# A change to a kernel

A Trainium2 kernel in raw Bass for eight cores. Each change is traced through the code before it is run; then its result is given, and at the end why.

## The inputs

From the reference program:

~~~python
kernel_name = 'mk_recurrent_d1_jaxref_1024_739be9'
~~~

The reference program's inputs, by name, type and shape, before any split over the cores:

~~~text
L0_attn_x: float32 [16, 4096, 1024]
L0_attn_time_decay: float32 [1024]
L0_attn_time_first: float32 [1024]
L0_attn_time_mix_k: float32 [1, 1, 1024]
L0_attn_time_mix_v: float32 [1, 1, 1024]
L0_attn_time_mix_r: float32 [1, 1, 1024]
L0_attn_Wk: float32 [1024, 1024]
L0_attn_Wv: float32 [1024, 1024]
L0_attn_Wr: float32 [1024, 1024]
L0_attn_Wo: float32 [1024, 1024]
L0_ffn_W_fc: float32 [4096, 1024]
L0_ffn_b_fc: float32 [4096]
L0_ffn_A_fc: float32 [16, 1024]
L0_ffn_B_fc: float32 [4096, 16]
L0_ffn_W_proj: float32 [1024, 4096]
L0_ffn_b_proj: float32 [1024]
L0_ffn_A_proj: float32 [16, 4096]
L0_ffn_B_proj: float32 [1024, 16]
~~~

## The kernel

This version passes the check below. Parts that the changes do not touch are left out, as marked.

~~~python
import numpy as np
import ml_dtypes
import concourse.bass as bass
import concourse.mybir as mybir
from concourse.bass_utils import run_bass_kernel_spmd
from contextlib import ExitStack
F32 = mybir.dt.float32
BF16 = mybir.dt.bfloat16
AF = mybir.ActivationFunctionType
ALU = mybir.AluOpType
AX = mybir.AxisListType
BF = ml_dtypes.bfloat16
C = 1024
CB = 8
FF = 4096
FB = 32
R = 16
TC = 512
NCH = 16
NCORE = 8
ROWS = 2 * 4096
XW = TC + 2
NSLAB = 56
RING = 8
MAGIC = 12582912.0
CAP = float(2 ** 40)
A_LEN = 50
def use_mid(i):
    return A_LEN * i + (8 if i == 0 else 0)
def use_r(i, db):
    return A_LEN * i + db + (0 if i == 0 else 1)
def use_fc(i, fb):
    return A_LEN * i + 9 + fb
def use_mid2(i):
    return A_LEN * i + 41
def use_pj(i, g):
    return A_LEN * i + 42 + g
def slab_r(i, db):
    return NSLAB * i + db
def slab_fc(i, fb):
    return NSLAB * i + 8 + 6 * (fb // 4) + fb % 4 + (2 if i == 0 else 0)
def slab_k(i, db):
    return NSLAB * i + 8 + 6 * db + (0 if i == 0 else 4)
def slab_v(i, db):
    return slab_k(i, db) + 1
def is_cast(n):
    if n < NSLAB:
        return n < 8 or (n - 8) % 6 < 2
    return n < NSLAB + 8 or (n < 2 * NSLAB and (n - NSLAB - 8) % 6 >= 4)
def is_rounded(n):
    return n < NSLAB and not is_cast(n)
def is_kept(n):
    return is_rounded(n) or (n >= NSLAB and is_cast(n))
def landed(n):
    return 16 * sum(1 for m in range(n % RING, n + 1, RING)
                    if is_cast(m) == is_cast(n) and not is_rounded(m))
def kept(n):
    return 16 * sum(1 for m in range(n % RING, n, RING) if is_kept(m))
FC_REST = [fb for fb in range(FB) if fb % 4]
FC_AT = [24 + fb // 4 if fb % 4 == 0 else FC_REST.index(fb) for fb in range(FB)]
PJ_AT = [16, 17, 18, 19] + list(range(16)) + list(range(20, 32))
def build_nc():
    nc = bass.Bass("TRN2", target_bir_lowering=False,
                   dynamic_dma_scratch_size=2048)
    def din(name, shape, dt=F32):
        return nc.dram_tensor(name, shape, dt, kind="ExternalInput").ap()
    xd = din("xd", [ROWS, C])
    y = nc.dram_tensor("y", [ROWS, C], F32, kind="ExternalOutput").ap()
# ... lines 69 to 77 left out
    def scratch(name, shape):
        return nc.dram_tensor(name, shape, BF16, kind="Internal").ap()
    wk_s = scratch("wk_s", [C, C]); wv_s = scratch("wv_s", [C, C])
    wr_s = scratch("wr_s", [C, C]); wfc_s = scratch("wfc_s", [FF, C])
    with ExitStack() as ctx:
        def sb(name, shape, dt=F32):
            return ctx.enter_context(nc.sbuf_tensor(name, shape, dt))
# ... lines 85 to 88 left out
        with nc.sbuf_tensor("first", [128, 2048], F32) as staged:
# ... lines 90 to 119 left out
        with nc.sbuf_tensor("stg", [128, 32 * 1024], F32) as staged:
# ... lines 121 to 129 left out
        def place(n, count=1):
            return stg[:, n * 1024:(n + count) * 1024]
# ... lines 132 to 136 left out
        PA = ctx.enter_context(nc.psum_tensor("PA", [128, 2048], F32))
        PK = ctx.enter_context(nc.psum_tensor("PK", [128, 1024], F32))
        PV = ctx.enter_context(nc.psum_tensor("PV", [128, 1024], F32))
        def sem(name):
            return ctx.enter_context(nc.semaphore("sem_" + name))
        pe_small = sem("pe_small"); pe_T = sem("pe_T")
        pe_mid = sem("pe_mid"); pe_w = sem("pe_w"); pe_fc = sem("pe_fc")
        pe_mid2 = sem("pe_mid2"); pe_pj = sem("pe_pj"); pe_o = sem("pe_o")
        a_A = sem("a_A"); a_T = sem("a_T"); a_ew = sem("a_ew"); a_q = sem("a_q"); a_fq = sem("a_fq")
        a_lv = sem("a_lv"); a_rs = sem("a_rs")
        a_a = sem("a_a"); a_b = sem("a_b"); a_e = sem("a_e")
        a_ln = sem("a_ln"); a_rd = sem("a_rd")
        v_const = sem("v_const"); v_vw = sem("v_vw")
        v_pm = sem("v_pm"); v_pmx = sem("v_pmx"); v_am = sem("v_am"); v_sc = sem("v_sc")
        v_scale = sem("v_scale"); v_inv = sem("v_inv"); v_qd = sem("v_qd")
        v_fq = sem("v_fq"); v_tr = sem("v_tr"); v_q1 = sem("v_q1"); v_bs = sem("v_bs")
# ... lines 153 to 172 left out
        N_SMALL = 5
        ALONE = (3, 7, 11, 15)
        MOVED = {41: 1, 42: -1}
        def bank_a(n):
            if n >= A_LEN:
                n += MOVED.get(n % A_LEN, 0)
            return PA[:, (n % 4) * 512:(n % 4 + 1) * 512]
        def bank_k(db):
            return PK[:, (db % 2) * 512:(db % 2 + 1) * 512]
        def bank_v(db):
            return PV[:, (db % 2) * 512:(db % 2 + 1) * 512]
        def bank_t(tb):
            return bank_k(tb).bitcast(BF16)
        def slot(n):
            return ring[:, (n % RING) * 1024:(n % RING + 1) * 1024]
# ... lines 188 to 193 left out
        with nc.Block() as block:
            @block.tensor
            def _(e):
                def open_a(n):
                    if n >= A_LEN and n % A_LEN in (41, 42, 45):
                        e.wait_ge(a_A, n - 3 + {41: 1, 42: -1, 45: 1}[n % A_LEN])
                    elif n >= 4:
                        e.wait_ge(a_A, n - 3)
                    return bank_a(n)
                def slab(n):
                    if is_rounded(n):
                        e.wait_ge(v_fq, 4 * ((n - 8) // 6) + (n - 8) % 6 - 1)
                    else:
                        e.wait_ge((q_cs if is_cast(n) else q_sl)[n % RING], landed(n))
                    return slot(n)
                def turn(c, tb):
                    e.wait_ge(v_xn, 4 * c + tb + 1)
                    if tb >= 2:
                        e.wait_ge(a_T, 4 * c + tb - 1)
                    elif c > 0:
                        e.wait_ge(v_e1, 8 * (c - 1) + 7 + tb)
                    for cb in range(CB):
                        t = e.transpose(bank_t(tb)[:, cb * 128:(cb + 1) * 128],
                                        xnn[:, tb * 1024 + cb * 128:
                                            tb * 1024 + (cb + 1) * 128], s_eyeb[:, :])
                    t.then_inc(pe_T, 1)
                def product(dst, w, rhs, width, off, done):
                    for cb in range(CB):
                        o = cb * width + off
                        t = e.matmul(dst, w[:, cb * 128:(cb + 1) * 128],
                                     rhs[:, o:o + 512], start=(cb == 0), stop=(cb == 7))
                    t.then_inc(done, 1)
                def middle(i):
                    p = open_a(use_mid(i))
                    for cb in range(CB):
                        if i > 0 and cb == 0:
                            e.wait_ge(a_T, 4 * (i + 1))
                        o = cb * XW + 2
                        t = e.matmul(p, afc[:, cb * 128:(cb + 1) * 128],
                                     xn_ct[:, o:o + 512], start=(cb == 0), stop=(cb == 7))
                    t.then_inc(pe_mid, 1)
                def receive(i):
                    e.wait_ge(v_mr, 8 * (i + 1))
                    for db in range(8):
                        p = open_a(use_r(i, db))
                        product(p, slab(slab_r(i, db)), xr, 512, 0, pe_w)
                def key_value(i, db):
                    if db == 0:
                        e.wait_ge(v_mv, 8 * (i + 1))
                    if i == 0 and db == 1:
                        e.wait_ge(v_scale, 1)
                    if db >= 2 or i > 0:
                        e.wait_ge(v_e1, 8 * i + db - 1)
                    product(bank_k(db), slab(slab_k(i, db)), xk, 512, 0, pe_w)
                    if db >= 2:
                        e.wait_ge(v_bv, 8 * i + db - 1)
                    elif i > 0:
                        e.wait_ge(v_sg, 8 * (i - 1) + 7 + db)
                    product(bank_v(db), slab(slab_v(i, db)), xv, 512, 0, pe_w)
                def expand(i, db):
                    for fb in range(4 * db, 4 * db + 4):
                        p = open_a(use_fc(i, fb))
                        w = slab(slab_fc(i, fb))
                        for cb in range(CB):
                            o = cb * XW + 2
                            t = e.matmul(p, w[:, cb * 128:(cb + 1) * 128],
                                         xn_ct[:, o:o + 512], start=(cb == 0), stop=False)
                        t.then_inc(pe_w, 1)
                    if db == 0:
                        e.wait_ge(a_A, use_mid(i) + 1)
                    for j in range(4):
                        t = e.matmul(bank_a(use_fc(i, 4 * db + j)),
                                     bfc[32 * j:32 * j + 32, db * 128:(db + 1) * 128],
                                     mid[32 * j:32 * j + 32, :], start=False, stop=True,
                                     tile_position=(32 * j, 0))
                    t.then_inc(pe_fc, 1)
                def project(i, g):
                    tb, half = g // 2, g % 2
                    p = open_a(use_pj(i, g))
                    for fb in range(FB):
                        if g == 0 and fb >= 28:
                            e.wait_ge(a_A, use_fc(i, fb) + 1)
                        o = fb * 1024 + half * 512
                        e.matmul(p, h[:, fb * 512 + tb * 128:fb * 512 + (tb + 1) * 128],
                                 wpj[:, o:o + 512], start=(fb == 0), stop=False)
                def project_end(i, g):
                    tb, half = g // 2, g % 2
                    if g == 0:
                        e.wait_ge(a_A, use_mid2(i) + 1)
                        if i == 0:
                            e.wait_ge(q_hml, 16 * 3)
                    e.matmul(bank_a(use_pj(i, g)), mid2[:, tb * 128:(tb + 1) * 128],
                             bpj[:, half * 512:(half + 1) * 512],
                             start=False, stop=True).then_inc(pe_pj, 1)
                def project_first():
                    for g in range(3):
                        open_a(use_pj(0, g))
                    for fb in range(FB):
                        if fb % 2 == 0:
                            e.wait_ge(v_qd, fb // 2 + 1)
                        for g in range(3):
                            tb, half = g // 2, g % 2
                            o = fb * 1024 + half * 512
                            e.matmul(bank_a(use_pj(0, g)),
                                     h[:, fb * 512 + tb * 128:fb * 512 + (tb + 1) * 128],
                                     wpj[:, o:o + 512], start=(fb == 0), stop=False)
                def magnitude(m):
                    if m == 1:
                        e.wait_ge(v_e1, 8)
                        e.wait_ge(v_bv, 8)
                    e.wait_ge(v_pmx, m + 1)
                    e.transpose(PK[0:1, 512:640], am[:, 0:1], s_eyef[:, :]
                                ).then_inc(pe_small, 1)
                    e.wait_ge(v_am, m + 1)
                    e.matmul(PV[:, 512:513], s_ones[:, :], am[0:1, 1:2],
                             start=True, stop=True).then_inc(pe_small, 1)
                def middle2(i):
                    p = open_a(use_mid2(i))
                    if i == 0:
                        e.wait_ge(a_A, use_fc(i, FB - 1) + 1)
                    for fb in range(FB):
                        j = fb % 4
                        t = e.matmul(p[32 * j:32 * j + 32, :], apj[:, fb * 32:(fb + 1) * 32],
                                     h[:, fb * 512:(fb + 1) * 512],
                                     start=(fb < 4), stop=(fb >= FB - 4),
                                     tile_position=(0, 32 * j))
                    t.then_inc(pe_mid2, 1)
                def output(i, g):
                    tb, half = g // 2, g % 2
                    if g == 0:
                        if i == 0:
                            e.wait_ge(q_wo, 16 * 8)
                        e.wait_ge(v_rw, 8 * (i + 1))
                    else:
                        if g >= 2:
                            e.wait_ge(v_sg, 8 * i + g - 1)
                    for cb in range(CB):
                        o = cb * 512 + tb * 128
                        wo_at = cb * 1024 + half * 512
                        t = e.matmul(bank_v(g), sr[:, o:o + 128], wo[:, wo_at:wo_at + 512],
                                     start=(cb == 0), stop=(cb == 7))
                    t.then_inc(pe_o, 1)
                e.wait_ge(q_small, 16 * N_SMALL)
                for tb in range(4):
                    turn(0, tb)
                receive(0)
                e.wait_ge(q_a, 16 * 10)
                middle(0)
                key_value(0, 0)
                magnitude(0)
                expand(0, 0)
                for db in range(1, 8):
                    key_value(0, db)
                    expand(0, db)
                middle2(0)
                for tb in range(4):
                    turn(1, tb)
                magnitude(1)
                project_first()
                for g in range(3):
                    project_end(0, g)
                project(0, 3)
                for g in range(3):
                    output(0, g)
                project_end(0, 3)
                output(0, 3)
                for g in range(4, 8):
                    project(0, g)
                    project_end(0, g)
                    output(0, g)
                for i in range(1, NCH):
                    middle(i)
                    receive(i)
                    for db in range(8):
                        expand(i, db)
                        key_value(i, db)
                    project(i, 0)
                    if i + 1 < NCH:
                        turn(i + 1, 0)
# ... lines 373 to 387 left out
            def _(e):
                def tokens(c, tb):
                    if c == 0 and tb >= 2:
                        return first[:, (tb - 2) * 1024:(tb - 1) * 1024]
                    return xld[:, tb % 2 * 1024:(tb % 2 + 1) * 1024]
                def stats(c, tb):
                    m = 4 * c + tb
                    s = tb % 2
                    e.wait_ge(q_x[s], 16 * (m // 2 + 1))
                    if c > 0:
                        e.wait_ge(v_ag, m - 3)
                    for half in range(2):
                        e.bn_stats(st[:, tb * 12 + half * 6:tb * 12 + half * 6 + 6],
                                   tokens(c, tb)[:, half * 512:half * 512 + 512]
                                   ).then_inc(v_st, 1)
                    if c > 0:
                        e.wait_ge(v_xn, m - 3)
                        e.wait_ge(a_lv, 2 * c - 2 + tb // 2 + 1)
                    e.wait_ge(v_st, 2 * m + 2)
                    e.bn_aggr(mv[:, 2 * tb:2 * tb + 2], st[:, tb * 12:tb * 12 + 12]
                              ).then_inc(v_ag, 1)
                def normalise(c, tb):
                    m = 4 * c + tb
                    e.wait_ge(a_rs, 2 * c + tb // 2 + 1)
                    e.wait_ge(v_ag, m + 1)
                    if c == 1:
                        e.wait_ge(v_fq, 6)
                    elif c > 1:
                        e.wait_ge(pe_T, m - 3)
                    e.tensor_scalar(xnn[:, tb * 1024:(tb + 1) * 1024],
                                    tokens(c, tb),
                                    mv[:, 2 * tb:2 * tb + 1], rs[:, tb:tb + 1],
                                    ALU.subtract, ALU.mult).then_inc(v_xn, 1)
                def previous(c):
                    if c % 8 == 0:
                        e.memset(xn3[:, :, 1:2], 0.0).then_inc(v_pv, 1)
                    else:
                        e.wait_ge(v_mv, 8 * c)
                        e.tensor_copy(xn3[:, :, 1:2], xn3[:, :, 513:514]
                                      ).then_inc(v_pv, 1)
                def mix(c, cb):
# ... lines 429 to 432 left out
                    if cb == 0:
                        e.wait_ge(a_T, 4 * (c + 1))
                        e.wait_ge(v_pv, c + 1)
                        if c > 0:
# ... lines 437 to 502 left out
                def wkv_tail(i, db):
                    k = 8 * i + db
                    e.wait_ge(a_rd, k + 1)
                    e.wait_ge(v_num, k + 1)
                    e.tensor_tensor(num[:, :], num[:, :], den[:, :], ALU.mult
                                    ).then_inc(v_t1, 1)
                    e.wait_ge(v_t1, k + 1)
                    e.wait_ge(a_A, use_r(i, db) + 1)
                    e.tensor_tensor(sr[:, db * 512:(db + 1) * 512], num[:, :],
                                    sr[:, db * 512:(db + 1) * 512], ALU.mult
                                    ).then_inc(v_rw, 1)
                def final(i, g):
                    n = 8 * i + g
                    s, gs = n % 3, g % 2
                    gate = gt[:, gs * 512:(gs + 1) * 512]
                    rest = xres[:, s * 512:(s + 1) * 512]
                    e.wait_ge(a_A, use_pj(i, g) + 1)
                    e.wait_ge(pe_o, n + 1)
                    e.tensor_tensor(gate, gate, bank_v(g), ALU.mult).then_inc(v_sg, 1)
                    e.wait_ge(v_sg, n + 1)
                    e.wait_ge(q_xr[s], 16 * (n // 3 + 1))
                    e.tensor_tensor(rest, rest, gate, ALU.add).then_inc(v_y, 1)
# ... lines 525 to 534 left out
                def largest(s, at, count):
                    e.tensor_reduce(pm[:, s:s + 1], place(at, count), AX.X, ALU.max,
                                    apply_absolute_value=True).then_inc(v_pm, 1)
                def largest_fc(s):
                    e.wait_ge(q_stg[s], 16)
                    largest(s, 4 * s, 4)
                def largest_proj(s):
                    e.wait_ge(q_pj[s - 1], 16)
                    if s == 1:
                        largest(13 + s, 4, 2)
                    else:
                        largest(13 + s, 3 * s, 3)
                def largest_transit(t):
                    e.wait_ge(q_tr, 16 * (t + 1))
                    e.tensor_reduce(pm[:, 8 + t:9 + t], transit, AX.X, ALU.max,
                                    apply_absolute_value=True).then_inc(v_tr, 1)
                def scale(m):
                    if m == 0:
                        e.wait_ge(v_pm, 8)
                        e.tensor_reduce(am[:, 0:1], pm[:, 0:8], AX.X, ALU.max
                                        ).then_inc(v_pmx, 1)
                    else:
                        e.wait_ge(v_pm, 15)
                        e.wait_ge(v_tr, 6)
                        e.wait_ge(pe_small, 2)
                        e.tensor_reduce(am[:, 0:1], pm[:, 8:21], AX.X, ALU.max
                                        ).then_inc(v_pmx, 1)
                    e.wait_ge(pe_small, 2 * m + 1)
                    e.tensor_reduce(am[0:1, 1:2], PK[0:1, 512:640], AX.X, ALU.max
                                    ).then_inc(v_am, 1)
                    e.wait_ge(pe_small, 2 * m + 2)
                    e.tensor_scalar(scl[:, 3 * m:3 * m + 1], PV[:, 512:513], 1.0 / 127.0,
                                    None, ALU.mult).then_inc(v_scale, 1)
                    e.wait_ge(v_scale, m + 1)
                    e.reciprocal(scl[:, 3 * m + 1:3 * m + 2], scl[:, 3 * m:3 * m + 1]
                                 ).then_inc(v_inv, 1)
                    e.wait_ge(v_inv, m + 1)
                    e.tensor_scalar(scl[:, 3 * m + 2:3 * m + 3],
                                    scl[:, 3 * m + 1:3 * m + 2], 2.0, None, ALU.mult
                                    ).then_inc(v_sc, 1)
                def round_fc(fb):
                    n = slab_fc(0, fb)
                    e.wait_ge(a_fq, fb + 1)
                    e.wait_ge(pe_w, n - RING + 1)
                    if kept(n) > 0:
                        e.wait_ge(q_st[n % RING], kept(n))
                    e.tensor_scalar(slot(n), place(FC_AT[fb]), MAGIC, 127.0,
                                    ALU.subtract, ALU.min).then_inc(v_fq, 1)
                def round_proj(j):
                    if 10 <= j < 15:
                        e.wait_ge(q_rr[j - 10], 16)
                    if j in ALONE:
                        e.tensor_scalar(pairs[j], pairs[j], scl[:, 4:5], MAGIC,
                                        ALU.mult, ALU.add).then_inc(v_q1, 1)
                        e.wait_ge(v_q1, ALONE.index(j) + 1)
                    else:
                        e.wait_ge(a_q, j + 1 - sum(1 for a in ALONE if a < j))
                    if j > 0:
                        e.wait_ge(v_qd, j)
                    e.tensor_scalar(wpj[:, j * 2048:(j + 1) * 2048],
                                    first[:, :] if j == 0 else pairs[j], MAGIC, 127.0,
                                    ALU.subtract, ALU.min).then_inc(v_qd, 1)
                def split_bias():
                    e.wait_ge(v_sc, 2)
                    e.tensor_scalar(bt[:, :], vec[:, 72:80], scl[:, 4:5], None, ALU.mult
                                    ).then_inc(v_bs, 1)
                    for n in range(3):
                        part = bh[:, 8 * n:8 * n + 8]
                        e.wait_ge(v_bs, 2 * n + 1)
                        e.tensor_copy(part, bt[:, :]).then_inc(v_bs, 1)
                        if n < 2:
                            e.wait_ge(v_bs, 2 * n + 2)
                            e.tensor_tensor(bt[:, :], bt[:, :], part, ALU.subtract
                                            ).then_inc(v_bs, 1)
                largest_fc(1)
                for cb in range(CB):
                    mix(0, cb)
                for s in (2, 3, 4, 5, 6, 7, 0):
                    largest_fc(s)
                scale(0)
                e.memset(car[:, :], 0.0).then_inc(v_car, 1)
                for s in range(8):
                    wkv_front(0, s)
                    if s == 0:
                        for fb in range(4):
                            round_fc(fb)
                    if s > 0:
                        wkv_tail(0, s - 1)
                    wkv_back(0, s)
                    if s == 3:
                        normalise(1, 0)
                        normalise(1, 1)
                        previous(1)
                    if s == 6:
                        normalise(1, 2)
                        normalise(1, 3)
                    if s < 7:
                        for fb in range(4 * s + 4, 4 * s + 8):
                            round_fc(fb)
                    if s < 6:
                        largest_transit(s)
                    if s >= 2:
                        largest_proj(s - 1)
                    if s == 1:
                        stats(1, 0)
                        stats(1, 1)
                    if s == 4:
                        stats(1, 2)
                        stats(1, 3)
                wkv_tail(0, 7)
                largest_proj(7)
                scale(1)
                split_bias()
                for j in range(16):
                    round_proj(j)
                for g in range(8):
                    final(0, g)
                    if 1 <= g <= 4:
                        mix(1, 2 * g - 2)
                        mix(1, 2 * g - 1)
                for i in range(1, NCH):
                    ahead = i + 1 < NCH
                    if i % 8 == 0:
                        e.wait_ge(v_co, 8 * i)
                        e.memset(car[:, :], 0.0).then_inc(v_car, 1)
                    if ahead:
                        stats(i + 1, 0)
                        stats(i + 1, 1)
                    for db in range(8):
                        wkv_front(i, db)
                        if db > 0:
                            wkv_tail(i, db - 1)
                        wkv_back(i, db)
                        if ahead:
                            if db == 1:
                                normalise(i + 1, 0)
                                normalise(i + 1, 1)
                                previous(i + 1)
                            if db == 3:
                                stats(i + 1, 2)
                                stats(i + 1, 3)
                            if db == 5:
                                normalise(i + 1, 2)
                                normalise(i + 1, 3)
                    wkv_tail(i, 7)
                    for g in range(8):
                        final(i, g)
                        if ahead and 1 <= g <= 4:
                            mix(i + 1, 2 * g - 2)
                            mix(i + 1, 2 * g - 1)
            @block.scalar
            def _(e):
                def deviation(c, pair):
                    lo = 2 * pair
                    e.wait_ge(v_ag, 4 * c + lo + 2)
                    if c > 0:
                        e.wait_ge(v_xn, 4 * (c - 1) + lo + 2)
                    e.activation(out=rs[:, lo:lo + 2],
                                 in_=mv3[:, lo:lo + 2, 1:2].rearrange("p t one -> p (t one)"),
                                 func=AF.Ln, bias=cst[:, 0:1]).then_inc(a_lv, 1)
                    e.wait_ge(a_lv, 2 * c + pair + 1)
                    e.activation(out=rs[:, lo:lo + 2], in_=rs[:, lo:lo + 2], func=AF.Exp,
                                 scale=-0.5).then_inc(a_rs, 1)
                def turned(c, tb):
                    e.wait_ge(pe_T, 4 * c + tb + 1)
                    if tb == 0 and c > 0:
                        e.wait_ge(pe_fc, 8 * c)
                        e.wait_ge(v_pv, c + 1)
                    e.copy(xn3[:, :, 2 + tb * 128:2 + (tb + 1) * 128],
                           bank_t(tb).rearrange("p (cb t) -> p cb t", t=128)
                           ).then_inc(a_T, 1)
                def inverse(i, db):
                    k = 8 * i + db
                    e.wait_ge(v_den, k + 1)
                    e.activation(out=den[:, :], in_=den[:, :], func=AF.Ln
                                 ).then_inc(a_ln, 1)
                    e.wait_ge(a_ln, k + 1)
                    e.activation(out=den[:, :], in_=den[:, :], func=AF.Exp, scale=-1.0
                                 ).then_inc(a_rd, 1)
                def terms(i, db):
                    k = 8 * i + db
                    e.wait_ge(v_e1, k + 1)
                    e.activation(out=ab[:, 0:512], in_=e1[:, :], func=AF.Exp, scale=-1.0,
                                 bias=vw[:, db:db + 1]).then_inc(a_a, 1)
                    e.activation(out=ab[:, 512:1024], in_=e1[:, :], func=AF.Exp,
                                 bias=ew[:, db:db + 1]).then_inc(a_b, 1)
                    e.activation(out=ee[:, :], in_=e1[:, :], func=AF.Exp,
                                 bias=vec[:, 8 + db:9 + db]).then_inc(a_e, 1)
                def gate(i, g):
                    n = use_pj(i, g)
                    e.wait_ge(pe_pj, 8 * i + g + 1)
                    if 8 * i + g >= 2:
                        e.wait_ge(v_y, 8 * i + g - 1)
                    e.activation(out=gt[:, (g % 2) * 512:(g % 2 + 1) * 512], in_=bank_a(n),
                                 func=AF.Silu, scale=scl[:, 3:4]).then_inc(a_A, 1)
                e.wait_ge(q_small, 16 * N_SMALL)
                e.activation(out=ew[:, :], in_=vec[:, 0:8], func=AF.Exp).then_inc(a_ew, 1)
                e.wait_ge(v_const, 2)
                deviation(0, 0)
                deviation(0, 1)
                for tb in range(4):
                    turned(0, tb)
                def sigmoid(i, db):
                    e.wait_ge(pe_w, slab_r(i, db) + 1)
                    if i > 0 and db == 0:
                        e.wait_ge(pe_o, 8 * i)
                    e.activation(out=sr[:, db * 512:(db + 1) * 512],
                                 in_=bank_a(use_r(i, db)), func=AF.Sigmoid
                                 ).then_inc(a_A, 1)
                def middle(i):
                    e.wait_ge(pe_mid, i + 1)
                    if i > 0:
                        e.wait_ge(pe_fc, 8 * i)
                    e.activation(out=mid[:, :], in_=bank_a(use_mid(i)),
                                 func=AF.Copy, scale=scl[:, 2:3]).then_inc(a_A, 1)
                def middle2(i):
                    e.wait_ge(pe_mid2, i + 1)
                    e.activation(out=mid2[:, :], in_=bank_a(use_mid2(i)), func=AF.Identity,
                                 scale=scl[:, 5:6], bias=s_ones3[:, 0:1]).then_inc(a_A, 1)
                def gelu(i, fb):
                    e.wait_ge(pe_fc, 8 * i + fb // 4 + 1)
                    if i > 0 and fb == 0:
                        e.wait_ge(pe_pj, 8 * i)
                    e.activation(out=h[:, fb * 512:(fb + 1) * 512],
                                 in_=bank_a(use_fc(i, fb)), func=AF.Gelu,
                                 scale=scl[:, 0:1], bias=vec[:, 40 + fb:41 + fb]
                                 ).then_inc(a_A, 1)
                def quotient_fc(fb):
                    part = place(FC_AT[fb])
                    e.activation(out=part, in_=part, func=AF.Identity, scale=scl[:, 1:2],
                                 bias=cst[:, 1:2]).then_inc(a_fq, 1)
                def stage_proj(s):
                    e.wait_ge(v_fq, 4 * s + 4)
                    at, count = (4, 2) if s == 1 else (3 * s, 3)
                    n = at - 4
                    e.dma_start(out=place(at, count).rearrange("p (i c) -> p i c", i=count),
                                in_=w_wpj[n * 128:(n + count) * 128, :].rearrange(
                                    "(i p) c -> p i c", p=128)).then_inc(q_pj[s - 1], 16)
                def pass_pair(t):
                    if t > 0:
                        e.wait_ge(v_tr, t)
                    n = 20 + 2 * t
                    e.dma_start(out=transit.rearrange("p (i c) -> p i c", i=2),
                                in_=w_wpj[n * 128:(n + 2) * 128, :].rearrange(
                                    "(i p) c -> p i c", p=128)).then_inc(q_tr, 16)
                for db in range(8):
                    sigmoid(0, db)
                e.wait_ge(v_sc, 1)
                pass_pair(0)
                for fb in range(4):
                    quotient_fc(fb)
                middle(0)
                terms(0, 0)
                for fb in range(4, 8):
                    quotient_fc(fb)
                for db in range(8):
                    if db > 0:
                        inverse(0, db - 1)
                        terms(0, db)
                        stage_proj(db)
                        if db < 6:
                            pass_pair(db)
                    if db == 2 or db == 5:
                        deviation(1, db // 3)
                    for fb in range(4 * db, 4 * db + 4):
                        gelu(0, fb)
                    if db < 6:
                        for fb in range(4 * db + 8, 4 * db + 12):
                            quotient_fc(fb)
                for tb in range(4):
                    turned(1, tb)
                inverse(0, 7)
                e.wait_ge(v_sc, 2)
                e.wait_ge(v_rw, 8)
                for j in range(16):
                    if 10 <= j < 15:
                        e.wait_ge(q_rr[j - 10], 16)
                    if j not in ALONE:
                        e.activation(out=first[:, :] if j == 0 else pairs[j], in_=pairs[j], func=AF.Identity,
                                     scale=scl[:, 4:5], bias=cst[:, 1:2]).then_inc(a_q, 1)
                middle2(0)
                for g in range(8):
                    gate(0, g)
                for i in range(1, NCH):
                    ahead = i + 1 < NCH
                    middle(i)
                    for db in range(8):
                        sigmoid(i, db)
                    for db in range(8):
                        for fb in range(4 * db, 4 * db + 4):
                            gelu(i, fb)
                        if db > 0:
                            inverse(i, db - 1)
                        if ahead and db % 4 == 0:
                            deviation(i + 1, db // 4)
                        terms(i, db)
                    inverse(i, 7)
                    if ahead:
                        turned(i + 1, 0)
                        turned(i + 1, 1)
                    middle2(i)
                    if ahead:
                        turned(i + 1, 2)
                        turned(i + 1, 3)
                    for g in range(8):
                        gate(i, g)
            @block.gpsimd
            def _(e):
                def cast_slab(n, src, row):
                    if n >= RING:
                        e.wait_ge(pe_w, n - RING + 1)
                    if kept(n) > 0:
                        e.wait_ge(q_st[n % RING], kept(n))
                    e.dma_start(out=slot(n), in_=src[row * 128:(row + 1) * 128, :]
                                ).then_inc(q_cs[n % RING], 16)
                def fetch_pair(j):
                    n = 2 * j
                    e.dma_start(out=pairs[j].rearrange("p (i c) -> p i c", i=2),
                                in_=w_wpj[n * 128:(n + 2) * 128, :].rearrange(
                                    "(i p) c -> p i c", p=128)).then_inc(q_rr[j - 10], 16)
                for s in range(2):
                    e.wait_ge(q_x[s], 16 * 2)
                for db in range(8):
                    cast_slab(slab_r(0, db), w_wr, db)
                e.memset(bfc[:, :], 0.0).then_inc(g_pad, 1)
                e.wait_ge(g_pad, 1)
                e.memset(bpj[:, :], 0.0).then_inc(g_pad, 1)
                e.wait_ge(g_pad, 2)
                e.dma_start(out=afc[:, :], in_=w_afc[:, :]).then_inc(q_a, 16)
                e.dma_start(out=apj[:, :], in_=w_apj[:, :]).then_inc(q_a, 16)
                for j in range(4):
                    e.dma_start(out=bfc[32 * j:32 * j + R, :],
                                in_=w_bfcB[R * j:R * (j + 1), :]).then_inc(q_a, 16)
                    e.dma_start(out=bpj[32 * j:32 * j + R, :], in_=w_bpjB[:, :]
                                ).then_inc(q_a, 16)
                for db in range(8):
                    cast_slab(slab_k(0, db), w_wk, db)
                    cast_slab(slab_v(0, db), w_wv, db)
                e.wait_ge(pe_w, slab_k(0, 7) + 1)
                fetch_pair(12)
                e.wait_ge(pe_w, slab_v(0, 7) + 1)
                fetch_pair(13)
                for s in range(4):
                    e.wait_ge(q_st[s], kept(NSLAB + s))
                fetch_pair(10)
                e.wait_ge(pe_w, NSLAB)
                for s in range(4, 8):
                    e.wait_ge(q_st[s], kept(NSLAB + s))
                fetch_pair(11)
                e.wait_ge(v_den, 8)
                e.wait_ge(v_p, 8)
                e.wait_ge(v_num, 8)
                fetch_pair(14)
                e.wait_ge(v_bs, 6)
                for n in range(3):
                    e.dma_start(out=bpj[32 * n + R:32 * n + R + 1, :].rearrange(
                        "one (p j) -> one p j", j=8),
                        in_=bh[:, 8 * n:8 * n + 8]).then_inc(q_hml, 16)
                e.wait_ge(v_qd, 10)
                for db in range(8):
                    e.dma_start(out=wo[:, db * 1024:(db + 1) * 1024],
                                in_=w_wo[db * 128:(db + 1) * 128, :]).then_inc(q_wo, 16)
                e.wait_ge(v_qd, 12)
                for db in range(8):
                    cast_slab(slab_r(1, db), w_wr, db)
                for db in range(8):
                    cast_slab(slab_k(1, db), w_wk, db)
                    cast_slab(slab_v(1, db), w_wv, db)
            @block.sync
            def _(e):
                def fetch_x(c, tb):
                    m = 4 * c + tb
                    s = tb % 2
                    room = xld[:, s * 1024:(s + 1) * 1024]
                    if c == 0 and tb >= 2:
                        room = first[:, s * 1024:(s + 1) * 1024]
                    elif m >= 2:
                        e.wait_ge(v_xn, m - 1)
                    if c == 1 and tb < 2:
                        e.wait_ge(v_fq, 3)
                    e.dma_start(out=room,
                                in_=xd[m * 128:(m + 1) * 128, :]).then_inc(q_x[s], 16)
                def fetch_slab(n, src, row):
                    e.wait_ge(pe_w, n - RING + 1)
                    if is_kept(n - RING):
                        e.wait_ge(q_st[n % RING], kept(n))
                    e.dma_start(out=slot(n), in_=src[row * 128:(row + 1) * 128, :]
                                ).then_inc(q_sl[n % RING], 16)
                def fetch_rest(n):
                    s, i, g = n % 3, n // 8, n % 8
                    if n >= 3:
                        e.wait_ge(q_y[s], 16 * (n // 3))
                    r0 = i * TC + (g // 2) * 128
                    e.dma_start(out=xres[:, s * 512:(s + 1) * 512],
                                in_=xd[r0:r0 + 128, (g % 2) * 512:(g % 2 + 1) * 512]
                                ).then_inc(q_xr[s], 16)
                def store(n):
                    s, i, g = n % 3, n // 8, n % 8
                    r0 = i * TC + (g // 2) * 128
                    e.wait_ge(v_y, n + 1)
                    e.dma_start(out=y[r0:r0 + 128, (g % 2) * 512:(g % 2 + 1) * 512],
                                in_=xres[:, s * 512:(s + 1) * 512]).then_inc(q_y[s], 16)
                def stage_fc(s):
                    e.dma_start(out=place(4 * s, 4).rearrange("p (i c) -> p i c", i=4),
                                in_=w_wfc[s * 512:(s + 1) * 512, :].rearrange(
                                    "(i p) c -> p i c", p=128)).then_inc(q_stg[s], 16)
                def keep_cast(n, dst, row):
                    e.wait_ge(q_cs[n % RING], landed(n))
                    e.dma_start(out=dst[row * 128:(row + 1) * 128, :], in_=slot(n)
                                ).then_inc(q_st[n % RING], 16)
                def keep_fc(fb):
                    n = slab_fc(0, fb)
                    e.wait_ge(v_fq, fb + 1)
                    e.dma_start(out=wfc_s[fb * 128:(fb + 1) * 128, :], in_=slot(n)
                                ).then_inc(q_st[n % RING], 16)
                for tb in range(4):
                    fetch_x(0, tb)
                e.dma_start(out=vec[:, :], in_=w_vec[:, :]).then_inc(q_small, 16)
                e.dma_start(out=s_eyeb[:, :], in_=eye_b[:, :]).then_inc(q_small, 16)
                e.dma_start(out=s_eyef[:, :], in_=eye_f[:, :]).then_inc(q_small, 16)
                e.dma_start(out=s_ones[:, :], in_=ones1[:, :]).then_inc(q_small, 16)
                e.dma_start(out=s_ones3[:, :], in_=ones3[:, :]).then_inc(q_small, 16)
                for s in range(1, 8):
                    stage_fc(s)
                e.wait_ge(v_xn, 4)
                e.wait_ge(pe_T, 4)
                stage_fc(0)
                for fb in range(4):
                    keep_fc(fb)
                for s in range(7):
                    for fb in range(4 * s + 4, 4 * s + 8):
                        keep_fc(fb)
                    if s == 0:
                        fetch_x(1, 0)
                        fetch_x(1, 1)
                    if s == 3:
                        fetch_x(1, 2)
                        fetch_x(1, 3)
                    if s == 6:
                        fetch_x(2, 0)
                        fetch_x(2, 1)
                e.wait_ge(v_qd, 16)
                for n in range(3):
                    fetch_rest(n)
                for i in range(NCH):
                    if i == 1:
                        for s in range(RING):
                            e.wait_ge(q_st[s], kept(NSLAB + s))
                        for db in range(8):
                            keep_cast(slab_r(1, db), wr_s, db)
                    if i > 0:
                        for db in range(8):
                            for fb in range(4 * db, 4 * db + 4):
                                fetch_slab(slab_fc(i, fb), wfc_s, fb)
                            if i == 1:
                                if db > 0:
                                    keep_cast(slab_k(1, db - 1), wk_s, db - 1)
                                    keep_cast(slab_v(1, db - 1), wv_s, db - 1)
                            else:
                                fetch_slab(slab_k(i, db), wk_s, db)
                                fetch_slab(slab_v(i, db), wv_s, db)
                            if i + 1 < NCH and db == 3:
                                fetch_x(i + 1, 2)
                                fetch_x(i + 1, 3)
                            if i + 2 < NCH and db == 7:
                                fetch_x(i + 2, 0)
                                fetch_x(i + 2, 1)
                        if i == 1:
                            keep_cast(slab_k(1, 7), wk_s, 7)
                            keep_cast(slab_v(1, 7), wv_s, 7)
                            for s in range(RING):
                                e.wait_ge(q_st[s], kept(2 * NSLAB + s))
                        if i + 1 < NCH:
                            for db in range(8):
                                fetch_slab(slab_r(i + 1, db), wr_s, db)
                    for g in range(8):
                        store(8 * i + g)
                        if 8 * i + g + 3 < 8 * NCH:
                            fetch_rest(8 * i + g + 3)
                for s in range(3):
                    e.wait_ge(q_y[s], 16 * len(range(s, 8 * NCH, 3)))
    return nc
_NC_CACHE = [None]
def kernel(L0_attn_x, L0_attn_time_decay, L0_attn_time_first, L0_attn_time_mix_k,
           L0_attn_time_mix_v, L0_attn_time_mix_r, L0_attn_Wk, L0_attn_Wv,
           L0_attn_Wr, L0_attn_Wo, L0_ffn_W_fc, L0_ffn_b_fc, L0_ffn_A_fc,
           L0_ffn_B_fc, L0_ffn_W_proj, L0_ffn_b_proj, L0_ffn_A_proj,
           L0_ffn_B_proj):
    f32 = lambda a: np.asarray(a, dtype=np.float32)
    x = np.ascontiguousarray(f32(L0_attn_x))
    def cols(a):
        return f32(a).reshape(-1, 128).T
    def slabs(w):
        n = w.shape[0] // 128
        return np.ascontiguousarray(
            f32(w).reshape(n, 128, 8, 128).transpose(0, 3, 2, 1).reshape(n * 128, 1024))
    def blocks(w, order):
        return np.ascontiguousarray(w.reshape(-1, 128, C)[order].reshape(-1, C))
    def taps(a, width, at):
        n = a.shape[1] // 128
        t = f32(a).reshape(R, n, 128).transpose(2, 1, 0)
        out = np.zeros((128, n, width), dtype=np.float32)
        for c in at:
            out[:, :, c:c + R] = t
        return out.reshape(128, n * width)
    ones3 = np.zeros((128, 1), dtype=np.float32)
    ones3[[R, 32 + R, 64 + R]] = 1.0
    common = {
        "w_vec": np.ascontiguousarray(np.concatenate(
            [cols(L0_attn_time_decay), cols(L0_attn_time_first), cols(L0_attn_time_mix_k),
             cols(L0_attn_time_mix_v), cols(L0_attn_time_mix_r), cols(L0_ffn_b_fc),
             f32(L0_ffn_b_proj).reshape(128, 8)], axis=1)),
        "w_wk": slabs(f32(L0_attn_Wk)), "w_wv": slabs(f32(L0_attn_Wv)),
        "w_wr": slabs(f32(L0_attn_Wr)),
        "w_wo": np.ascontiguousarray(f32(L0_attn_Wo).T),
        "w_wfc": blocks(slabs(f32(L0_ffn_W_fc)), [FC_AT.index(n) for n in range(FB)]),
        "w_wpj": blocks(f32(L0_ffn_W_proj).T, PJ_AT),
        "w_afc": taps(f32(L0_ffn_A_fc), 128, (0, 32, 64, 96)),
        "w_apj": taps(f32(L0_ffn_A_proj), 32, (0,)),
        "w_bfcB": np.ascontiguousarray(
            f32(L0_ffn_B_fc).reshape(8, 4, 128, R).transpose(1, 3, 0, 2).reshape(4 * R, C)),
        "w_bpjB": np.ascontiguousarray(f32(L0_ffn_B_proj).T),
        "eye_f": np.eye(128, dtype=np.float32),
        "eye_b": np.eye(128).astype(BF),
        "ones3": ones3,
        "ones1": np.ones((1, 128), dtype=np.float32),
    }
    in_maps = []
    for c in range(NCORE):
        m = dict(common)
        m["xd"] = np.ascontiguousarray(x[2 * c:2 * c + 2].reshape(ROWS, C))
        in_maps.append(m)
    if _NC_CACHE[0] is None:
        _NC_CACHE[0] = build_nc()
    nc = _NC_CACHE[0]
    res = run_bass_kernel_spmd(nc, in_maps, core_ids=list(range(NCORE)))
    out = np.empty((16, 4096, 1024), dtype=np.float32)
    for c in range(NCORE):
        out[2 * c:2 * c + 2] = res.results[c]["y"].reshape(2, 4096, 1024)
    return out
~~~

## The check

Each version is built for the chip and then run in the instruction-level simulator with its race detector on. The run must end, and the outputs must be finite and agree with the reference within bounds. A version can fail by a data race, a semaphore race, a deadlock, NaN or inf, wrong values, a read of memory that it has not written, or a refusal by the build. The simulator fills memory that was never written with NaN and refuses most reads of bytes that still belong to an earlier tile.

## Change 1, to the kernel above

~~~diff
--- before.py
+++ after.py
@@ -631,8 +631,6 @@
                     if s < 7:
                         for fb in range(4 * s + 4, 4 * s + 8):
                             round_fc(fb)
-                    if s < 6:
-                        largest_transit(s)
                     if s >= 2:
                         largest_proj(s - 1)
                     if s == 1:
@@ -641,6 +639,8 @@
                     if s == 4:
                         stats(1, 2)
                         stats(1, 3)
+                    if s < 6:
+                        largest_transit(s)
                 wkv_tail(0, 7)
                 largest_proj(7)
                 scale(1)
@@ -791,19 +791,19 @@
                     if db > 0:
                         inverse(0, db - 1)
                         terms(0, db)
-                        stage_proj(db)
                         if db < 6:
                             pass_pair(db)
+                        stage_proj(db)
                     if db == 2 or db == 5:
                         deviation(1, db // 3)
-                    for fb in range(4 * db, 4 * db + 4):
-                        gelu(0, fb)
                     if db < 6:
                         for fb in range(4 * db + 8, 4 * db + 12):
                             quotient_fc(fb)
+                    for fb in range(4 * db, 4 * db + 4):
+                        gelu(0, fb)
+                inverse(0, 7)
                 for tb in range(4):
                     turned(1, tb)
-                inverse(0, 7)
                 e.wait_ge(v_sc, 2)
                 e.wait_ge(v_rw, 8)
                 for j in range(16):
@@ -868,6 +868,8 @@
                     e.dma_start(out=bpj[32 * j:32 * j + R, :], in_=w_bpjB[:, :]
                                 ).then_inc(q_a, 16)
                 for db in range(8):
+                    if db == 1:
+                        e.wait_ge(v_pm, 8)
                     cast_slab(slab_k(0, db), w_wk, db)
                     cast_slab(slab_v(0, db), w_wv, db)
                 e.wait_ge(pe_w, slab_k(0, 7) + 1)
@@ -980,8 +982,6 @@
                     if i == 1:
                         for s in range(RING):
                             e.wait_ge(q_st[s], kept(NSLAB + s))
-                        for db in range(8):
-                            keep_cast(slab_r(1, db), wr_s, db)
                     if i > 0:
                         for db in range(8):
                             for fb in range(4 * db, 4 * db + 4):
@@ -1011,6 +1011,9 @@
                         store(8 * i + g)
                         if 8 * i + g + 3 < 8 * NCH:
                             fetch_rest(8 * i + g + 3)
+                        if i == 0 and g >= 4:
+                            for db in (2 * g - 8, 2 * g - 7):
+                                keep_cast(slab_r(1, db), wr_s, db)
                 for s in range(3):
                     e.wait_ge(q_y[s], 16 * len(range(s, 8 * NCH, 3)))
     return nc
~~~

### Trace

1. Hunks in order.
   - Vector: `largest_transit(s)` moves after `largest_proj(s - 1)` and `stats` (`transit`, `pm`, `v_tr`).
   - Scalar: `pass_pair(db)` moves before `stage_proj(db)`; `quotient_fc` moves before `gelu(0, fb)`; `inverse(0, 7)` moves before the four `turned(1, tb)` (`den`, `a_rd`, PK banks, `xn3`, `a_T`).
   - Gpsimd: a new `v_pm` >= 8 wait precedes the db=1 casts.
   - Sync: `keep_cast(slab_r(1, db))` moves into stores g=4..7 of i=0 (`q_cs`, `q_st`, `wr_s`).

2. Transit on vector. Does `v_tr` now close a cycle? `pass_pair(t)` waits `v_tr` >= t.
   - t=1 needs the end of vector s=0, where only rounds 0..7 precede it. Their quotients 0..7 are issued before the scalar loop.
   - t=2 needs s=1, including `stats(1, 0)`: `q_x[0]` >= 48, from `fetch_x(1, 0)`, issued after `keep_fc(7)`, hence `v_fq` >= 8, reached at s=0.
   - t=5 needs s=4, with `largest_proj(3)` (`stage_proj(3)`, scalar db=3) and `stats(1, 2)` (`fetch_x(1, 2)` after `v_fq` 20 at s=3, and `v_xn` >= 5 from s=3).
   - The last call, s=5, follows `pass_pair(5)`.
   
   All sources lie earlier, so there is no cycle.

3. Scalar `stage_proj` after `pass_pair`. `stage_proj(db)` waits `v_fq` >= 4*db+4, reached in vector s=db-1, the same trip that supplies `v_tr` db. `largest_proj(db - 2)` in that trip needs only an earlier `stage_proj`. At db=7 no pair is passed. This closes.

4. Quotients before gelu. `quotient_fc` has no wait and works in place. At db=0 it handles fb 8..11, at `FC_AT` 26, 6, 7, 8; at db=5, fb 28..31, at 31, 21, 22, 23. `stage_proj(5)` writes 15..17, which is disjoint. Its inputs come from staging measured before `scale(0)`, and scalar waited `v_sc` >= 1. Issuing earlier only feeds `round_fc` sooner.

5. Gpsimd wait. `v_pm` 8 comes from eight `largest_fc` calls. The last reads `q_stg[0]`, issued after `v_xn` 4 and `pe_T` 4. All come before `scale(0)`, and `key_value(0, 0)` has its db=0 casts ungated. The printed part of `mix` waits on `a_T` 4 and `v_pv`; the rest is left out. No printed line makes those eight reductions need slab 14.

6. Sync stores. Slabs 56..63 are cast after `v_qd` 12 with `pe_w` >= 49..56, all from chunk 0. None depends on store 4 onward, so `keep_cast` cannot hang there. Can the retained `q_st[s]` wait for `kept(56+s)` be met wrongly? Gpsimd waited that same value before each cast, and sync waited `q_cs`, so the older increments are already ordered. The later cast into slot 4, slab 68, waits `kept(68)`, which includes slab 60's store. This closes.

7. `inverse(0, 7)` before `turned(1, tb)`: can it block? It waits `v_den` 8, from vector s=7, whose printed waits need `a_rd` 7 (scalar db=7) and chunk 0 products. `wkv_front` and `wkv_back` are left out; no printed need for `a_T` above 4 appears.

8. What did the old position order? PE runs `turn(1, 0..3)` and then `magnitude(1)`. `turn(1, 3)` writes `bank_t(3)`, which is `bank_k(3)`, PK columns 512:1024. `turned(1, 3)` on scalar reads that bank. `magnitude(1)` then writes `PK[0:1, 512:640]`. Its waits are `v_e1` 8, `v_bv` 8 and `v_pmx` 2; it has no `a_T` 8 wait. `turn(1, 3)` itself waited only `a_T` >= 4+3-1 = 6, which is `turned(1, 1)`.

9. Does `v_pmx` 2 still imply `turned(1, 3)`? It follows `wkv_tail(0, 7)`, which waits `a_rd` >= 8, from `inverse(0, 7)`. Formerly that increment followed `turned(1, 3)` in scalar's strict FIFO, so the chain covered the read. Now it precedes all four copies. The other inputs of `scale(1)` are `v_pm` 15 (`stage_proj(7)`), `v_tr` 6 and `pe_small` 2, all from earlier work. None follows `turned(1, 3)`.

10. So PE's transpose into PK bank 1, partition 0, and scalar's copy out of that bank have no ordering. The Trainium skill's PSUM page says different engines in one bank and quadrant must be kept apart by semaphores, because the hardware does not arbitrate. The vector read of `PK[0:1, 512:640]` in `scale(1)` is likewise unordered with the copy.

11. Weighing: the other moves keep their waits. The lost `a_rd` ordering leaves an unordered write against a read of the same bytes on every schedule, whatever the timing. The forecast is a data race on PK bank 1 between `magnitude(1)` and `turned(1, 3)`.

Verdict before the run: it fails with a data race (chance of passing: 5 in 100).

### Result

The version failed with a data race.

~~~text
PsumBankConflict: PSUM bank conflict (core 0): PE WRITE(PK) and the earlier Activation READ(PK) both use PSUM bank 5, partitions 0-31, and nothing orders them: the earlier instruction is Activation instruction #143 and engine PE is only synchronized with Activation instructions through #141.
Prior Instruction I-23346 : ACT TensorCopy out=[dt.bfloat16@xn_ct_set+386:[[4112, 128], [514, 8], [1, 128]]] in=[dt.bfloat16@PK_set+1024:[[2048, 128], [1, 1024]]]  update:S[sem_a_T]++1
Current Instruction I-764 :  PE Matmult out=[dt.float32@PK_set+512:[[1024, 1], [1, 128]]] in=[dt.float32@s_eyef_set:[[128, 128], [1, 128]], dt.float32@am_set:[[2, 128], [1, 1]]] start_tensor_calc=True stop_tensor_calc=True is_transpose=True tile_size=(128, 32) tile_position=(0, 0)  update:S[sem_pe_small]++1
~~~

## Trying a fix

Steps 8 to 10 found this fault. The read is `turned(1, 3)`: offset 386 is 2 + 3 * 128. The write is the transpose into `PK[0:1, 512:640]` in `magnitude(1)`. Activation #141 is `turned(1, 1)`, known to PE through `a_T` >= 6; #143 needs `a_T` >= 8.

~~~diff
--- before.py
+++ after.py
@@ -300,4 +300,5 @@
                 def magnitude(m):
                     if m == 1:
+                        e.wait_ge(a_T, 8)
                         e.wait_ge(v_e1, 8)
                         e.wait_ge(v_bv, 8)
~~~

The wait for `a_T` 8 puts all four copies before the transpose, and `pe_small` 3 then carries that order to the vector read. PE has already issued `turn(1, 0..3)`, and neither `inverse(0, 7)` nor the copies need `magnitude(1)`, so no printed cycle appears. The next increment of `a_T` follows a later `turn`. The risk is another order that `a_rd` 8 used to supply in a left-out line, or a fault in the moved stores. Chance of passing: 88 in 100.

The patched version passed the check.

The pass confirms that `e.wait_ge(a_T, 8)` cures the fault: PE now waits for the last copy itself. It gives up no part of the change and no overlap that the passing kernel had, since there `magnitude(1)` already followed all four copies. Putting `inverse(0, 7)` back behind them would also mend it, at the cost of that move. No run tested any one hunk alone, and the patched version was not run on a chip.

## Why change 1 failed

Two engines that touch one PSUM bank and quadrant need an order between them; the Trainium skill's PSUM page says so. Before the change, the `a_rd` 8 wait in `wkv_tail(0, 7)`, passed on through `v_pmx`, supplied it, because `inverse(0, 7)` stood behind the copies. By the same page a collision raises an error and colliding readers mostly get wrong data, so a chip run can end in either if the two overlap.

The trace in hindsight. Steps 8 to 10 decided it, with the right pair and the right lost chain.

Two statements are false. Step 11 says that "the other moves keep their waits"; the sync move does not keep all of its own: the `keep_cast` calls formerly followed `e.wait_ge(q_st[s], kept(NSLAB + s))`, and in stores g=4 to 7 they precede it. Step 6 gave the reason this is covered, gpsimd's wait of the same value before each cast. Step 2 says that at vector s=0 "only rounds 0..7 precede" the end of the trip; `wkv_front(0, 0)` and `wkv_back(0, 0)` precede `largest_transit(0)` too, as they did before the change.

Steps 5 and 7 leaned on partly hidden `mix` and on hidden `wkv_front` and `wkv_back`. The pass of the patched version shows, for the simulator, that those moves together neither hang nor race. Step 10's vector read is ordered by the same patch, through `pe_small`.

To carry over. When an instruction that increments a semaphore is moved ahead of others on its FIFO engine, list what later waits on that semaphore implied about the instructions it crossed. Check that the memory they read or write, and each PSUM bank and quadrant they touch, is still ordered against the other engines that use it.
